# A change to a kernel

A Trainium2 kernel in raw Bass. Each change is traced through the code before it is run; then its result is given, and at the end why.

## The inputs

From the reference program:

~~~python
kernel_name = 'mk_flamingo_gated_d4_seqx_r8_b4f111'
~~~

The reference program's inputs, by name, type and shape:

~~~text
x: float32 [16, 128, 128]
ctx_1024: float32 [16, 128, 128]
mask_BxS2_bk0: bool [16, 128]
mask_Bx1xSxS2_ik1: int32 [16, 1, 128, 128]
mask_Bx1x1xS2_ik0: int32 [16, 1, 1, 128]
g_xattn: float32 [4]
g_ffn: float32 [4]
L0_xattn_ln_x_g: float32 [128]
L0_xattn_ln_x_b: float32 [128]
L0_xattn_ln_l_g: float32 [128]
L0_xattn_ln_l_b: float32 [128]
L0_xattn_q_gamma: float32 [64]
L0_xattn_k_gamma: float32 [64]
L0_xattn_W_q: float32 [128, 128]
L0_xattn_W_kv: float32 [128, 256]
L0_xattn_W_out: float32 [128, 128]
L0_xattn_b_out: float32 [128]
L0_ffn_gate_weight: float32 [16, 128]
L0_ffn_expert_up: float32 [16, 128, 64]
L0_ffn_expert_down: float32 [16, 64, 128]
L0_ffn_shared_up: float32 [128, 256]
L0_ffn_shared_down: float32 [256, 128]
L1_xattn_Wq: float32 [128, 1024]
L1_xattn_Wk: float32 [128, 1024]
L1_xattn_Wv: float32 [128, 1024]
L1_xattn_Wo: float32 [1024, 128]
L1_xattn_bo: float32 [128]
L1_ffn_W_fc: float32 [512, 128]
L1_ffn_b_fc: float32 [512]
L1_ffn_A_fc: float32 [16, 128]
L1_ffn_B_fc: float32 [512, 16]
L1_ffn_W_proj: float32 [128, 512]
L1_ffn_b_proj: float32 [128]
L1_ffn_A_proj: float32 [16, 512]
L1_ffn_B_proj: float32 [128, 16]
L2_xattn_Wq: float32 [128, 128]
L2_xattn_bq: float32 [128]
L2_xattn_Wk: float32 [128, 128]
L2_xattn_bk: float32 [128]
L2_xattn_Wv: float32 [128, 128]
L2_xattn_bv: float32 [128]
L2_xattn_Wo: float32 [128, 128]
L2_xattn_bo: float32 [128]
L2_ffn_gate_w: float32 [8, 128]
L2_ffn_expert_w: float32 [8, 128, 128]
L2_ffn_expert_b: float32 [8, 128]
L2_ffn_combine_w: float32 [128, 128]
L3_xattn_wq: float32 [128, 128]
L3_xattn_bq: float32 [128]
L3_xattn_wk: float32 [128, 128]
L3_xattn_bk: float32 [128]
L3_xattn_wv: float32 [128, 128]
L3_xattn_bv: float32 [128]
L3_xattn_wo: float32 [128, 128]
L3_xattn_bo: float32 [128]
L3_ffn_gate_weight: float32 [32, 128]
L3_ffn_e_score_correction_bias: float32 [32]
L3_ffn_experts_gate_up: float32 [32, 128, 128]
L3_ffn_experts_down: float32 [32, 128, 64]
L3_ffn_shared_gate_w: float32 [128, 128]
L3_ffn_shared_up_w: float32 [128, 128]
L3_ffn_shared_down_w: float32 [128, 128]
~~~

## The kernel

This version passes the check below. Parts that the changes do not touch are left out, as marked.

~~~python
import concourse.bass as bass
from concourse import mybir
from contextlib import ExitStack
F32 = mybir.dt.float32
BF16 = mybir.dt.bfloat16
I32 = mybir.dt.int32
U8 = mybir.dt.uint8
ALU = mybir.AluOpType
ACT = mybir.ActivationFunctionType
AX = mybir.AxisListType
P = 128
NB = 16
T = NB * P
GB = 4
NG = NB // GB
GT = GB * P
# ... lines 17 to 31 left out
class Kernel:
    def __init__(self, nc, ctx, dram, out):
        self.nc, self.ctx, self.dram, self.out = nc, ctx, dram, out
        self.psum = ctx.enter_context(nc.psum_tensor("psum", [P, 8, 512], F32))
        self.bank = [self.psum[:, i, :] for i in range(8)]
        sb = self.sb
        self.x = sb("x", [P, T])
        self.xnt = sb("xnt", [P, T])
        self.ctx_tok = sb("ctx_tok", [P, T])
        self.ctxt = sb("ctxt", [P, T])
        self.big = [sb(f"big{i}", [P, T]) for i in range(3)]
        self.negb = sb("negb", [P, T])
# ... lines 44 to 51 left out
        self.pick = sb("pick", [P, 8, P], BF16)
# ... lines 53 to 60 left out
        self.mv = sb("mv", [P, NB * 2])
# ... lines 62 to 71 left out
    def sb(self, name, shape, dt=F32):
        return self.ctx.enter_context(self.nc.sbuf_tensor(name, shape, dt))
    def sem(self, name):
        one = self.nc.alloc_semaphore(name)
# ... lines 76 to 78 left out
        self.own, made = [], []
# ... lines 80 to 106 left out
        for one in self.own:
# ... lines 108 to 110 left out
    def turned_masks(self):
        spare = self.mask2[:, :].bitcast(BF16)
# ... lines 113 to 115 left out
        for g, to in enumerate(self.turned_masks()[1:], 1):
# ... lines 117 to 119 left out
    def full_mask_rows(self, b, g):
        mask = self.turned_masks()[g]
        for r in range(4):
            of, to = slice(32 * r, 32 * r + 32), (r + g) % 4
# ... lines 124 to 148 left out
    def __init__(self, tensor, scalar, vector, gpsimd, sync, ready, added=None, over=None):
        self.tensor, self.scalar, self.vector, self.gpsimd, self.sync = tensor, scalar, vector, gpsimd, sync
        self.ready, self.added, self.over = ready, added, over
def in_turn(programs):
    for n, one in enumerate(programs):
# ... lines 154 to 161 left out
    def __init__(self, k, at=0):
        self.k, self.at = k, at
# ... lines 164 to 191 left out
def place_weights(k):
    for n, width in WEIGHTS.items():
        k.w[n] = {"g3": k.ctx_tok, "u3": k.big[1]}.get(n) or k.sb("w_" + n, [P, width])
# ... lines 195 to 198 left out
    k.loaded = {n: k.sem(n + "_loaded") for n in ("x", "second_x", "ctx", "second_ctx", "first", "mask", "xt", "ctxt", "rows")}
def first_loads(k, sp):
    d, half = k.dram, T // 2
# ... lines 202 to 206 left out
    sp.dma_start(k.mask0[:, :], d["mask0"]).then_inc(k.loaded["mask"], 16)
    sp.dma_start(k.ctx_tok[:, 0:half], d["ctx"][:, 0:half]).then_inc(k.loaded["ctx"], 16)
    sp.dma_start(k.ctx_tok[:, half:T], d["ctx"][:, half:T]).then_inc(k.loaded["second_ctx"], 16)
    sp.dma_start(k.xnt[:, :], d["xt"]).then_inc(k.loaded["xt"], 16)
    sp.dma_start(k.ctxt[:, :], d["ctxt"]).then_inc(k.loaded["ctxt"], 16)
    sp.dma_start(k.rows[:, :], d["rows"]).then_inc(k.loaded["rows"], 16)
    sp.dma_start(k.w["wo0"][:, :], d["wo0"]).then_inc(k.loaded["rows"], 16)
def constants(k, pool, made):
    pool.memset(k.ident[:, :], 0.0).then_inc(made, 1)
    pool.memset(k.headmask8[:, :], 1.0).then_inc(made, 1)
    pool.memset(k.ones8[:, :, :], 0.0).then_inc(made, 1)
    pool.memset(k.minus_half[:, :], -0.5)
    pool.wait_ge(made, 3)
    pool.affine_select(out=k.ident[:, :], in_=k.ident[:, :], compare_op=ALU.not_equal, fill=1.0,
                       base=0, pattern=[[-1, P]], channel_multiplier=1).then_inc(made, 1)
    m = k.headmask8[:, :]
    pool.affine_select(out=m, in_=m, compare_op=ALU.is_ge, fill=0.0, base=0, pattern=[[-8, 16]],
                       channel_multiplier=1).then_inc(made, 1)
    pool.wait_ge(made, 5)
    pool.affine_select(out=m, in_=m, compare_op=ALU.is_ge, fill=0.0, base=7, pattern=[[8, 16]],
                       channel_multiplier=-1).then_inc(made, 1)
# ... lines 228 to 230 left out
class NormalisedTail:
    def __init__(self, k, a, S, out, per):
        self.k, self.S, self.out, self.per = k, S, out, per
        self.xn = a.take(2 * P * per, "p (n c) -> p n c", n=2)
        self.mv = k.mv[:, :].rearrange("p (b two) -> p b two", two=2)
        self.var, self.r, self.t, self.nr, self.nm = (k.rstd[:, n * NB:(n + 1) * NB] for n in range(5))
        self.links = 0
    def link(self, pool, ins):
# ... lines 239 to 248 stand in the diff
        self.link(pool, pool.tensor_tensor(t, t, var, ALU.mult))
# ... lines 250 to 256 stand in the diff
        if n >= 2:
            act.wait_ge(S["turned"], n - 1)
        for i in range(self.per):
# ... lines 260 to 265 stand in the diff
        pe.wait_ge(S["normed"], n + 1)
        if n:
            pe.wait_ge(S["kept"], n)
        for i in range(self.per):
            mm = pe.transpose(self.out(n)[:, i * P:(i + 1) * P], self.xn[:, n % 2, i * P:(i + 1) * P],
                              self.k.ident[:, :])
        mm.then_inc(S["turned"], 1)
    def keep(self, act, n):
        S, w = self.S, self.per * P
        act.wait_ge(S["turned"], n + 1)
        act.activation(self.k.xnt[:, n * w:(n + 1) * w], self.out(n)[:, 0:w], ACT.Copy)\
           .then_inc(S["kept"], 1)
def latent_attention(k):
    nc, bank, psum = k.nc, k.bank, k.psum
# ... lines 280 to 283 left out
    own_w, other_w = a.take(384), a.take(256)
    own_b, other_b = a.take(384), a.take(256)
    bn = a.take(2 * NB * 6, "p (n c) -> p n c", c=6)
    var, std, root, t, far = (a.take(2 * NB) for _ in range(5))
    sq = a.take(2 * 384, "p (n c) -> p n c", n=2)
    sums, norm, nt = (a.take(6 * NB) for _ in range(3))
    qt = a.take(2 * P, "p (n c) -> p n c", n=2)
    kt = a.take(2 * 256, "p (n c) -> p n c", n=2)
    prob = a.take(2 * 512, "p (n c) -> p n c", n=2)
    probt = a.take(2 * 512, "p (n c) -> p n c", n=2)
    nmax, shift, rsum, rinv = (a.take(4, "p (n h) -> p n h", n=2) for _ in range(4))
    ot = a.take(2 * P, "p (n c) -> p n c", n=2)
    bn_new = a.take(6)
    wq, wkv, wo = (k.w[n] for n in ("wq0", "wkv0", "wo0"))
    mask = k.negb[0:1, :].bitcast(BF16)[:, 0:(NB + 1) * P].rearrange("p (b c) -> p b c", c=P)
    S = {n: k.sem("a0_" + n) for n in
         ("ident", "made", "mask", "gained", "centred", "set", "stats", "rooted", "gates", "fixed", "proj", "put", "sq",
# ... lines 301 to 311 stand in the diff
    def sync(sp):
        first_loads(k, sp)
        load_weights(k, sp, [0, 1, 2, 3])
        yield
        yield
    def tensor(pe):
        def weights():
            pe.wait_ge(S["gained"], 6)
            pe.wait_ge(S["made"], 1)
# ... lines 321 to 323 left out
                pe.matmul(bank[2][:, c * P:(c + 1) * P], shifts[:, 0, :], w, start=True, stop=True)
            pe.matmul(bank[3][:, 0:256], shifts[:, 1, :], wkv[:, :], start=True, stop=True).then_inc(S["centred"], 1)
        def project(n):
            of = slice(n * P, (n + 1) * P)
# ... lines 328 to 343 stand in the diff
                pe.wait_ge(S["tq"], n)
# ... lines 345 to 415 stand in the diff
            act.wait_ge(k.loaded["first"], 48)
            act.wait_ge(S["ident"], 6)
            for at, w, gain in ((0, wkv[:, P:2 * P], "ln_l_g"), (P, wq[:, :], "ln_l_g"), (2 * P, wkv[:, 0:P], "ln_l_g"),
                                (3 * P, wkv[:, :], "ln_x_g")):
                act.activation(gained[:, at:at + w.shape[1]], w, ACT.Copy, scale=k.col(gain)).then_inc(S["gained"], 1)
            for n, name in enumerate(("ln_l_b", "ln_x_b")):
                act.activation(shifts[:, n, :], k.ident[:, :], ACT.Identity, scale=0.0, bias=k.col(name))\
                   .then_inc(S["gained"], 1)
            act.wait_ge(S["centred"], 1)
            act.activation(own_w, bank[0][:, 0:384], ACT.Copy).then_inc(S["set"], 1)
            act.activation(other_w, bank[1][:, 0:256], ACT.Copy).then_inc(S["set"], 1)
            act.wait_ge(S["centred"], 2)
            act.activation(own_b, bank[2][:, 0:384], ACT.Copy).then_inc(S["set"], 1)
            act.activation(other_b, bank[3][:, 0:256], ACT.Copy).then_inc(S["set"], 1)
        def square(n):
            act.wait_ge(S["put"], n + 1)
            if n >= 2:
                act.wait_ge(S["sum"], n - 1)
            act.activation(sq[:, n % 2, :], slot(n)[:, 128:512], ACT.Square).then_inc(S["sq"], 1)
        def exponential(n):
            act.wait_ge(S["shift"], n + 1)
            if n >= 2:
# ... lines 438 to 444 stand in the diff
        def keep_weights(n):
            act.wait_ge(S["pturn"], n + 1)
            if n >= 2:
                act.wait_ge(S["pv"], n - 1)
            act.activation(probt[:, n % 2, :], bank[6][:, :], ACT.Copy).then_inc(S["pt"], 1)
        def keep_turned(n):
            act.wait_ge(S["turn"], n + 1)
            if n == 0:
                act.wait_ge(S["fixed"], 1)
            if n >= 2:
                act.wait_ge(S["score"], n - 1)
            act.activation(qt[:, n % 2, :], bank[3][:, 0:P], ACT.Copy, scale=k.col("q_gamma"))
            act.activation(kt[:, n % 2, :], bank[3][:, P:3 * P], ACT.Copy).then_inc(S["tq"], 1)
        def keep_gathered(n):
# ... lines 459 to 461 left out
            act.activation(ot[:, n % 2, :], bank[7][:, 0:P], ACT.Copy).then_inc(S["o"], 1)
        weights()
        act.wait_ge(k.loaded["mask"], 16)
        act.wait_ge(S["mask"], 2)
        act.activation(mask[:, 0:NB, :].rearrange("p b c -> p (b c)"), k.mask0[:, :], ACT.Identity, scale=-MASKED,
                       bias=k.floor[0:1, :]).then_inc(S["mask"], 1)
        act.wait_ge(S["stats"], 7)
        act.activation(std, var, ACT.Sqrt).then_inc(S["rooted"], 1)
        act.wait_ge(k.loaded["rows"], 32)
# ... lines 471 to 494 stand in the diff
        def link(ins):
            stats[0] += 1
            ins.then_inc(S["stats"], 1)
            dve.wait_ge(S["stats"], stats[0])
        def masks():
            dve.wait_ge(S["ident"], 6)
            dve.tensor_scalar(centre, k.ident[:, :], 1.0 / P, None, ALU.subtract).then_inc(S["made"], 1)
            dve.tensor_reduce(k.headmask4[:, :], k.headmask8[:, :].rearrange("p (g i) -> p i g", g=4), AX.X,
                              ALU.add).then_inc(S["made"], 1)
            dve.tensor_reduce(k.pick8[:, :], k.ident[:, :].rearrange("p (m j) -> p j m", j=8), AX.X, ALU.add)\
               .then_inc(S["made"], 1)
            dve.wait_ge(S["made"], 3)
            dve.tensor_copy(k.pick[:, :, :], k.pick8[:, :].unsqueeze(2).broadcast_to([P, 8, P])).then_inc(S["made"], 1)
        def roots():
            for n in range(2 * NB):
                if n % 8 == 0:
                    dve.wait_ge(k.loaded[("x", "second_x", "ctx", "second_ctx")[n // 8]], 16)
                src, b = (k.x, k.ctx_tok)[n // NB], n % NB
                ins = dve.bn_stats(bn[:, n, :], src[:, b * P:(b + 1) * P])
            link(ins)
# ... lines 515 to 523 left out
            link(dve.reciprocal(root, std))
            link(dve.tensor_tensor(t, root, root, ALU.mult))
            link(dve.tensor_tensor(t, t, var, ALU.mult))
            link(dve.tensor_scalar(t, t, -0.5, 1.5, ALU.mult, ALU.add))
            link(dve.tensor_tensor(root, root, t, ALU.mult))
        def gated():
# ... lines 530 to 533 left out
            dve.tensor_scalar(wo[:, :], wo[:, :], k.gate[:, 0:1], None, ALU.mult)
            for name in ("bq2", "bq3"):
                dve.tensor_scalar(k.col(name), k.col(name), 8.0 ** -0.5, None, ALU.mult)
            dve.scalar_tensor_tensor(out=k.col("q_gamma"), in0=k.col("q_gamma"), scalar=0.125, in1=k.col("k_gamma"),
                                     op0=ALU.mult, op1=ALU.mult).then_inc(S["fixed"], 1)
        def put(n):
            dve.wait_ge(S["proj"], n + 1)
            if n == 0:
# ... lines 542 to 550 stand in the diff
            dve.wait_ge(S["sq"], n + 1)
            dve.tensor_reduce(sums[:, 6 * n:6 * n + 6], sq[:, n % 2, :].rearrange("p (h c) -> p h c", c=64), AX.X,
# ... lines 553 to 559 stand in the diff
            dve.tensor_tensor(shift[:, n % 2, :], nmax[:, n % 2, :], norm[:, 6 * n:6 * n + 2], ALU.mult)\
               .then_inc(S["shift"], 1)
        def total(n):
            dve.wait_ge(S["exp"], n + 1)
            dve.reciprocal(rinv[:, n % 2, :], rsum[:, n % 2, :]).then_inc(S["inv"], 1)
        def residual_of(n):
            xb = k.x[:, n * P:(n + 1) * P]
            if n % GB == 0:
# ... lines 568 to 577 stand in the diff
            dve.wait_ge(S["stated"], 2 * n + 1)
            dve.bn_aggr(k.mv[:, 2 * n:2 * n + 2], bn_new).then_inc(S["stated"], 1)
        masks()
        roots()
        yield
        for s in range(STEPS):
# ... lines 584 to 587 left out
            if 0 <= s - 7 < NB:
                residual_of(s - 7)
            if 0 <= s - 6 < NB:
                total(s - 6)
            if s < NB:
# ... lines 593 to 598 stand in the diff
        def link(ins):
            done[0] += 1
            ins.then_inc(S["rms"], 1)
            pool.wait_ge(S["rms"], done[0])
        def norms(p):
            of = slice(12 * p, 12 * p + 12)
            pool.wait_ge(S["sum"], 2 * p + 2)
            link(pool.tensor_scalar(sums[:, of], sums[:, of], 1.0 / 64, 1e-16, ALU.mult, ALU.max))
            link(pool.tensor_tensor(norm[:, of], sums[:, of], k.minus_half[:, 0:12], ALU.pow))
            link(pool.tensor_tensor(nt[:, of], norm[:, of], norm[:, of], ALU.mult))
            link(pool.tensor_tensor(nt[:, of], nt[:, of], sums[:, of], ALU.mult))
            link(pool.tensor_scalar(nt[:, of], nt[:, of], -0.5, 1.5, ALU.mult, ALU.add))
            link(pool.tensor_tensor(norm[:, of], norm[:, of], nt[:, of], ALU.mult))
        def keys(n):
            kn = slot(n)[:, 256:512].rearrange("p (h c) -> p h c", c=64)
            pool.tensor_tensor(kn, kn, norm[:, 6 * n + 2:6 * n + 6].unsqueeze(2).broadcast_to([P, 4, 64]), ALU.mult)\
                .then_inc(S["key"], 1)
        def biased(g):
            xg = k.x[:, g * GT:(g + 1) * GT].rearrange("p (b c) -> p b c", b=GB)
            if g == 0:
                pool.wait_ge(S["fixed"], 1)
            pool.tensor_tensor(xg, xg, k.gated_bo[:, 4, :].unsqueeze(1).broadcast_to([P, GB, P]), ALU.add)\
                .then_inc(S["xb"], 1)
        constants(k, pool, S["ident"])
        pool.memset(mask[:, NB, :], 0.0).then_inc(S["mask"], 1)
        pool.memset(k.floor[:, :], MASKED).then_inc(S["mask"], 1)
        pool.memset(k.combt[:, :], 0.0)
        for piece in range(4):
            selector_piece(pool, k, 16, 64, S["sel"], piece)
        yield
        for s in range(STEPS):
            if s >= 2 and s % 2 == 0 and s < NB + 2:
                norms((s - 2) // 2)
                keys(s - 2)
# ... lines 633 to 643 stand in the diff
def small_head_attention(k, prev, tag, sub, names, bias_q, bias_k, bv, bo, mask_rows, set_mask, weights_of, selectors,
                         turn_mask=None):
    nc, bank, psum = k.nc, k.bank, k.psum
    a = Arena(k)
    qt = a.take(2 * GT, "p (n c) -> p n c", n=2)
    kt = a.take(2 * GT, "p (n c) -> p n c", n=2)
# ... lines 650 to 652 left out
    prob = a.take(2 * T, "p (n c) -> p n c", n=2)
    probt = a.take(4 * 512, "p (n c) -> p n c", n=4)
    nmax = a.take(2 * 16, "p (n h) -> p n h", n=2)
    rinv = a.take(P)
    ot = a.take(2 * P, "p (n c) -> p n c", n=2)
    bn = a.take(6)
    wq, wk, wv, wo = (k.w[n] for n in names)
    scale = 8.0 ** -0.5
    S = {n: k.sem(f"{tag}_" + n) for n in
         (*(("rotated",) if turn_mask else ()), "setup", "stepped", "zero", "proj", "k", "q", "v", "km", "vp", "score", "max", "sub", "exp", "turn", "pt", "pv",
          "inv", "on", "out", "added", "stated", "xb", "sel", "chain", "root", "normed", "turned", "kept")}
    after = NormalisedTail(k, a, S, lambda n: bank[4], 2)
# ... lines 665 to 667 left out
    def filled(b):
        return 3 + sum(fills(n) is not None for n in range(b))
# ... lines 670 to 672 left out
    def tensor(pe):
        def project(g, which, out):
            s = slice(g * GT, (g + 1) * GT)
            if which == 0:
                mm = pe.matmul(out[:, :], wk[:, :], k.ctxt[:, s], start=True, stop=True)
            elif which == 1:
                prev.ready(pe, g)
                mm = pe.matmul(out[:, :], wq[:, :], k.xnt[:, s], start=True, stop=True)
            else:
                for b in range(GB):
                    mm = pe.matmul(out[:, b * P:(b + 1) * P],
                                   k.ctxt[:, (g * GB + b) * P:(g * GB + b + 1) * P], wv[:, :],
                                   start=True, stop=True)
            mm.then_inc(S["proj"], 1)
        def score(b):
            c, q = b % 2, qt[:, (b // GB) % 2, (b % GB) * P:(b % GB + 1) * P]
            for half in range(2):
                if b:
                    pe.wait_ge(S["sub"], 2 * b - 1 + half)
                elif half:
                    prev.added(pe)
                    pe.wait_ge(S["v"], 1)
                for g in (2 * half, 2 * half + 1):
                    for rows, lhs, rhs in mask_rows(b, g):
                        pe.matmul(bank[g][rows, :].rearrange("p (i c) -> p i c", i=4), lhs,
                                  rhs.unsqueeze(1).broadcast_to([rhs.shape[0], 4, P]),
                                  start=True, stop=False, skip_group_check=True)
            pe.wait_ge(S["q"], b // GB + 1)
            pe.wait_ge(S["km"], b + 1)
            for g in range(4):
                r = slice(32 * g, 32 * g + 32)
                mm = pe.matmul(bank[g][:, :], q[r, :], km[r, c, :, :].rearrange("p i c -> p (i c)"),
                               start=False, stop=True, skip_group_check=True)
            mm.then_inc(S["score"], 1)
        def turn(b, g):
            n = 4 * b + g
            if g % 2 == 0:
                pe.wait_ge(S["exp"], 2 * b + g // 2 + 1)
            if g == 0 and b >= 6 and b % 2 == 0:
                pe.wait_ge(S["kept"], (b - 6) // 2 + 1)
            if n >= 2:
                pe.wait_ge(S["pt"], n - 1)
            for i in range(4):
                h = 4 * g + i
                mm = pe.transpose(bank[4 + g % 2][:, i * P:(i + 1) * P],
                                  prob[:, b % 2, h * P:(h + 1) * P], k.ident[:, :])
            mm.then_inc(S["turn"], 1)
        def gather(b):
# ... lines 721 to 723 left out
            for g in range(4):
                pe.wait_ge(S["pt"], 4 * b + g + 1)
# ... lines 726 to 736 left out
        def out(b, fills_before):
            pe.wait_ge(S["on"], b + 1)
            if b:
                pe.wait_ge(S["added"], b)
            pe.wait_ge(S["v"] if fills_before % 3 == 0 else S["k"] if fills_before % 3 == 1 else S["q"],
                       -(-fills_before // 3))
            pe.matmul(bank[7][:, 0:P], ot[:, b % 2, :], wo[:, :], start=True, stop=True)\
              .then_inc(S["out"], 1)
# ... lines 745 to 852 left out
    def vector(dve):
        gate = k.gate[:, sub:sub + 1]
        def residual_of(b):
            xb = k.x[:, b * P:(b + 1) * P]
# ... lines 857 to 869 left out
            dve.tensor_tensor(ot[:, b % 2, :], bank[6][:, 0:P], rinv, ALU.mult).then_inc(S["on"], 1)
# ... lines 871 to 904 left out
def wide_attention(k, prev, tag, out_t, loads):
    nc, bank, psum, sub = k.nc, k.bank, k.psum, 2
    a = Arena(k)
    qt = a.take(2 * 1024, "p (n c) -> p n c", n=2)
    kt = a.take(2 * 1024, "p (n c) -> p n c", n=2)
    v = a.take(2 * 1024, "p (n c) -> p n c", n=2)
    prob = a.take(2 * 2048, "p (n h c) -> p n h c", n=2, h=16)
    probt = a.take(4 * 512, "p (n c) -> p n c", n=4)
    nmax = a.take(32, "p (n h) -> p n h", n=2)
    rsum = a.take(32, "p (n h) -> p n h", n=2)
    rinv = a.take(32, "p (n h) -> p n h", n=2)
    bn = a.take(6)
    ot = k.big[2][:, :].rearrange("p (n c) -> p n c", n=2)
    wq, wk, wv, wo = (k.w[n] for n in ("wq1", "wk1", "wv1", "wo1"))
    S = {n: k.sem(f"{tag}_" + n) for n in
         ("xb", "fill", "fillv", "kq", "v", "score", "max", "sub", "exp", "sum", "inv", "norm", "turn",
          "pt", "pv", "ot", "out", "read", "stated", "chain", "root", "normed", "turned", "kept")}
    after = NormalisedTail(k, a, S, lambda n: bank[7], 1)
# ... lines 923 to 939 left out
    def tensor(pe):
# ... lines 941 to 951 left out
        def score(u, half):
            if u:
                pe.wait_ge(S["sub"], 2 * u - 1 + half)
            elif half:
                prev.added(pe)
            pe.wait_ge(S["kq"], 4 * u + 4)
            for c in range(4):
                for r in range(2):
                    rows, at = slice(64 * r, 64 * r + 64), half * 512 + c * P
                    mm = pe.matmul(bank[2 * half + r][:, c * P:(c + 1) * P], qt[rows, u % 2, at:at + P],
                                   kt[rows, u % 2, at:at + P], start=True, stop=True)
            mm.then_inc(S["score"], 1)
        def turn(u, half):
            pe.wait_ge(S["norm"], 2 * u + half + 1)
            for t in (2 * half, 2 * half + 1):
                if t == 0:
                    pe.wait_ge(S["v"], 2 * u + 2)
                elif t == 1 and u:
                    pe.wait_ge(S["ot"], 2 * u)
                elif t > 1:
                    pe.wait_ge(S["pt"], 4 * u + t - 1)
                for n in range(4):
                    c, r = 2 * t + n // 2, n % 2
                    mm = pe.transpose(bank[4 + t % 2][:, n * P:(n + 1) * P],
                                      prob[:, u % 2, 8 * half + 4 * r + c % 4, :], k.ident[:, :])
                mm.then_inc(S["turn"], 1)
# ... lines 978 to 994 left out
        def project(u):
            pe.wait_ge(S["ot"], 2 * u + 2)
            if u + 1 == U:
                pe.wait_ge(S["read"], u)
            for c in range(8):
                one, other = wo[:, c * P:(c + 1) * P], ot[:, u % 2, c * P:(c + 1) * P]
                if u >= NB:
                    one, other = other, one
                mm = pe.matmul(bank[6][:, 0:P], one, other, start=(c == 0), stop=(c == 7))
            mm.then_inc(S["out"], 1)
# ... lines 1005 to 1084 left out
    def scalar(act):
# ... lines 1086 to 1096 left out
        def keep_turned(u, t):
            act.wait_ge(S["turn"], 4 * u + t + 1)
            act.activation(probt[:, t, :], bank[4 + t % 2][:, :], ACT.Copy).then_inc(S["pt"], 1)
# ... lines 1100 to 1145 left out
    def vector(dve):
# ... lines 1147 to 1160 left out
            dve.tensor_reduce(rsum[:, u % 2, h], prob[:, u % 2, h, :], AX.X, ALU.add).then_inc(S["sum"], 1)
            dve.wait_ge(S["sum"], 2 * u + half + 1)
            dve.reciprocal(rinv[:, u % 2, h], rsum[:, u % 2, h]).then_inc(S["inv"], 1)
        def finish(u):
# ... lines 1165 to 1171 left out
            xb = k.x[:, tokens(u)]
# ... lines 1173 to 1202 left out
class Route:
    NONE, MARK = -3e38, 3e38
# ... lines 1205 to 1207 left out
        self.spread, self.at = spread, at
# ... lines 1209 to 1224 left out
        self.S = {n: k.sem(f"{tag}_" + n) for n in
                  ("logit", "st", "turn", "chain", "shift", "exp", "parts", "turn2", "comb", "stored")}
    def logits(self, pe, prev, groups):
        k, S = self.k, self.S
# ... lines 1229 to 1233 left out
    def turn(self, pe):
        k, S = self.k, self.S
        pe.wait_ge(S["st"], 1)
        for c in range(GB):
            mm = pe.transpose(k.bank[5][:, c * P:(c + 1) * P], self.st[:, c * P:(c + 1) * P], k.ident[:, :])
        mm.then_inc(S["turn"], 1)
    def turn_back(self, pe, n):
        k, S, rows = self.k, self.S, 3 * self.E
# ... lines 1242 to 1253 left out
    def scores(self, act):
        k, S = self.k, self.S
        act.wait_ge(S["logit"], NG)
        act.activation(self.st, k.bank[self.at][:, :], ACT.Sigmoid if self.kind == "sigmoid" else ACT.Copy)\
           .then_inc(S["st"], 1)
# ... lines 1259 to 1261 left out
    def keep(self, act, n):
        k, S, rows = self.k, self.S, 3 * self.E
        g, whole = self.turns[n]
        act.wait_ge(S["turn2"], n + 1)
        if whole:
            act.activation(k.chosen[0:self.E, g * GT:(g + 1) * GT], k.bank[7][0:self.E, :], ACT.Copy)\
               .then_inc(S["comb"], 1)
            return
        act.activation(k.combt[0:rows, g * GT:(g + 1) * GT], k.bank[7][0:rows, :], ACT.Copy)\
           .then_inc(S["comb"], 1)
    def choose(self, dve):
        k, S, E, G, best = self.k, self.S, self.E, self.G, self.best
# ... lines 1274 to 1282 left out
        def mark(marked, val, n, count):
            for b in range(NB):
                ins = dve.max(best[:, b, :], val[:, b, 0:n])
# ... lines 1286 to 1288 left out
            for b in range(NB):
                ins = dve.match_replace(marked[:, b, :], best[:, b, :], val[:, b, :], self.MARK)
            link(ins)
        def ranked(val, out, count, cmp, rank):
            for e in range(G):
                ins = dve.memset(rank[:, :, e:e + 1], float(G - 1 - e))
# ... lines 1295 to 1306 left out
        for c in range(GB):
            ins = dve.tensor_copy(s[:, c::GB, :], k.bank[5][:, c * P:(c + 1) * P]
# ... lines 1309 to 1321 left out
        else:
# ... lines 1323 to 1342 left out
            for b in range(0, NB, 4):
                ins = dve.tensor_tensor(v[:, b:b + 4, 0:E].rearrange("p t (g s) -> p t g s", s=gs),
# ... lines 1345 to 1359 left out
def feed_forward(k, prev, tag, sub, tiles, function, ahead, lags, one_down=False, routing=None, spare=(), bias=None,
                 requantise=None, joint=False, on_act=False, head=None):
    nc, bank = k.nc, k.bank
# ... lines 1363 to 1379 left out
    if not last_sub:
        tail = Arena(k, TAIL_AT)
        xn = tail.take(2 * GT, "p (n c) -> p n c", n=2)
        bn, mv = tail.take(6 * GB, "p (b c) -> p b c", b=GB), tail.take(2 * NB, "p (b c) -> p b c", b=NB)
# ... lines 1384 to 1395 left out
    S = {n: k.sem(f"{tag}_" + n) for n in names}
    weighted = [t[3] is not None for t in tiles]
    W = sum(weighted)
    def made(n):
# ... lines 1400 to 1402 left out
    B = len(up_banks)
    head = head or B
    y = (bank[6], bank[6] if second else bank[2])
    turned = bank[7]
# ... lines 1407 to 1423 left out
    def tensor(pe):
# ... lines 1425 to 1447 left out
        def down(n):
# ... lines 1449 to 1468 left out
            for b in range(GB):
                mm = pe.matmul(y[g % 2][:, b * P:(b + 1) * P], h[:, b * P:(b + 1) * P], tiles[j][4],
                               start=j == 0 and b == 0, stop=j == J - 1,
                               skip_group_check=True)
            mm.then_inc(S["down"], 1)
        def turn(g):
            pe.wait_ge(S["normed"], g + 1)
            if g:
                pe.wait_ge(S["kept"], g)
            for b in range(GB):
                mm = pe.transpose(turned[:, b * P:(b + 1) * P], xn[:, g % 2, b * P:(b + 1) * P],
                                  k.ident[:, :])
            mm.then_inc(S["turned"], 1)
# ... lines 1482 to 1513 left out
    def scalar(act):
# ... lines 1515 to 1525 left out
        def scale_group(g):
# ... lines 1527 to 1529 left out
            for b in range(GB):
                at = g * GB + b
                ins = act.activation(xn[:, g % 2, b * P:(b + 1) * P], k.x[:, at * P:(at + 1) * P], ACT.Identity,
                                     scale=rstd[:, at:at + 1], bias=shift[:, at:at + 1])
# ... lines 1534 to 1557 left out
    def vector(dve):
# ... lines 1559 to 1575 left out
            dve.tensor_tensor(h3[:, c % H, :], weights, ring[n % R], ALU.mult).then_inc(S["made"], 1)
# ... lines 1577 to 1583 left out
        def statistics(g):
            dve.wait_ge(S["added"], g + 1)
            for b in range(GB):
                ins = dve.bn_stats(bn[:, b, :], k.x[:, (g * GB + b) * P:(g * GB + b + 1) * P])
            ins.then_inc(S["stated"], 1)
            dve.wait_ge(S["stated"], g + 1)
            for b in range(GB):
                ins = dve.bn_aggr(mv[:, g * GB + b, :], bn[:, b, :])
            ins.then_inc(S["aggr"], 1)
        def normalise_group(g):
# ... lines 1594 to 1596 left out
            for b in range(GB):
                dst = xn[:, g % 2, b * P:(b + 1) * P]
                ins = dve.tensor_scalar(dst, k.x[:, (g * GB + b) * P:(g * GB + b + 1) * P],
# ... lines 1600 to 1617 left out
    def gpsimd(pool):
# ... lines 1619 to 1625 left out
        def reciprocal_root(n):
            g0, g1 = roots[n]
            done = [(6 if on_act else 5) * n]
            of = slice(g0 * GB, g1 * GB)
# ... lines 1630 to 1666 left out
    def sync(sp):
# ... lines 1668 to 1670 left out
        def keep_chosen(g):
            of = slice(g * GT, (g + 1) * GT)
# ... lines 1673 to 1703 left out
class Requantise:
    def __init__(self, k, a, bank):
        self.k, self.bank = k, bank
# ... lines 1707 to 1709 left out
        self.chain, self.peaked, self.reduced, self.lora = (
            k.sem("l1w_" + n) for n in ("chain", "peak", "reduced", "lora"))
        self.weights = (k.w["wfc"], k.w["wproj"])
        self.done = 0
    def link(self, dve, ins):
        self.done += 1
        ins.then_inc(self.chain, 1)
        dve.wait_ge(self.chain, self.done)
    def vector(self, dve, m):
        k, bank, q, step_size, per_step = self.k, self.bank, self.q, self.step_size, self.per_step
# ... lines 1720 to 1735 left out
        elif 11 <= m <= 22:
# ... lines 1737 to 1742 left out
            elif piece == 2:
                self.link(dve, dve.tensor_scalar(q, q, -128.0, 127.0, ALU.max, ALU.min))
            elif piece == 3:
                self.link(dve, dve.scalar_tensor_tensor(out=q, in0=q, scalar=step_size[:, n:n + 1],
                                                        in1=w[:, :], op0=ALU.mult, op1=ALU.subtract))
            elif piece == 4:
# ... lines 1749 to 1753 left out
    def tensor(self, pe, m):
        k, bank = self.k, self.bank
# ... lines 1756 to 1758 left out
        elif m == 9:
# ... lines 1760 to 1762 left out
        elif m == 13:
            pe.wait_ge(self.chain, 2)
            pe.matmul(bank[:, :], k.w["afc"][:, :], k.w["bfct"][:, :], start=True, stop=True).then_inc(self.lora, 1)
        elif m == 19:
            pe.wait_ge(self.chain, 10)
# ... lines 1768 to 1771 left out
def build(nc, dram, out):
    ctx = ExitStack()
    with ctx:
# ... lines 1775 to 1781 left out
        up1 = [(cut("wfc", j), k.cols[:, C_BFC + j:C_BFC + j + 1], None, None, cut("wproj", j)) for j in range(4)]
        up2 = [(cut("ew2", j), k.cols[:, C_EB + j:C_EB + j + 1], None, k.sels[:, j * P:(j + 1) * P],
                w["comb2"][:, :]) for j in range(8)]
        up3 = [(cut("g3", j), None, cut("u3", j), k.sels[:, j * P:(j + 1) * P], cut("down3", j)) for j in range(16)]
        up3 += [(w["sg3"][:, :], None, w["su3"][:, :], None, w["sd3"][:, :])]
# ... lines 1787 to 1793 stand in the diff
            return wide_attention(k, prev, "ab1", k.big[0], g3u3)
        def f1(prev):
            return feed_forward(k, prev, "f1", 3, up1, ACT.Gelu, ahead=2, lags=(1, 3, 4), on_act=True,
                                bias=k.gated_bo[:, 3, :])
        def a2(prev):
# ... lines 1799 to 1801 left out
        def f2(prev):
            return feed_forward(k, prev, "f2", 5, up2, ACT.Silu, ahead=12, lags=(4, 7, 8), on_act=True, one_down=True,
                                spare=(k.big[0], k.big[2], k.negb),
# ... lines 1805 to 1810 left out
        def f3(prev):
            return feed_forward(k, prev, "f3", 7, up3, ACT.Silu, ahead=16, lags=(0, 0, 0),
                                spare=(k.big[0], k.big[2], k.negb, k.ctxt),
# ... lines 1814 to 1870 left out
    row = np.concatenate([gates, a["L2_xattn_bv"], a["L3_xattn_bv"], a["L3_ffn_e_score_correction_bias"],
                          a["L2_xattn_bo"], a["L3_xattn_bo"], a["L1_xattn_bo"], a["L1_ffn_b_proj"],
                          a["L0_xattn_b_out"]])
# ... lines 1874 to 1889 left out
~~~

## The check

Each version is built for the chip and then run in the instruction-level simulator with its race detector on. The run must end, and the outputs must be finite and agree with the reference within bounds. A version can fail by a data race, a semaphore race, a deadlock, NaN or inf, wrong values, a read of memory that it has not written, or a refusal by the build. The simulator fills memory that was never written with NaN and refuses most reads of bytes that still belong to an earlier tile. The race detector takes semaphore waits and drains, with what follows from them, as order. Queue order serves between TensorE's matmuls and transposes, except in the row-tile case below; on another engine it does not order a compute instruction's write after an earlier compute instruction's read, whatever the distance. It also counts as data races, when nothing orders them, two engines on one PSUM bank and 32-partition quadrant, reads included; two matmuls from different row tiles of one tiling mode into one bank and quadrant; and two Pool instructions in which different Q7 cores both read or both write the same 16 partitions, the cores being counted from each operand's start partition. A wait on an engine's compute instruction covers its earlier compute instructions. Most reads of SBUF or PSUM bytes last written under another tensor's name are refused, padding included.

## Change 1, to the kernel above

~~~diff
--- before.py
+++ after.py
@@ -239,10 +239,11 @@
         self.links += 1
         ins.then_inc(self.S["chain"], 1)
         pool.wait_ge(self.S["chain"], self.links)
-    def root(self, pool, n):
-        S, of = self.S, slice(n * self.per, (n + 1) * self.per)
+    def root(self, pool, n, to=None):
+        to = to or n + 1
+        S, of = self.S, slice(n * self.per, to * self.per)
         var, r, t, nr, nm = (one[:, of] for one in (self.var, self.r, self.t, self.nr, self.nm))
-        pool.wait_ge(S["stated"], 2 * (n + 1) * self.per)
+        pool.wait_ge(S["stated"], 2 * to * self.per)
         self.link(pool, pool.tensor_scalar(var, self.mv[:, of, 1], LN_EPS, None, ALU.add))
         self.link(pool, pool.tensor_tensor(r, var, self.k.minus_half[:, of], ALU.pow))
         self.link(pool, pool.tensor_tensor(t, r, r, ALU.mult))
@@ -250,7 +251,7 @@
         self.link(pool, pool.tensor_scalar(t, t, 0.5, -1.5, ALU.mult, ALU.add))
         self.link(pool, pool.tensor_tensor(nr, r, t, ALU.mult))
         pool.tensor_scalar(r, nr, -1.0, None, ALU.mult)
-        pool.tensor_tensor(nm, self.mv[:, of, 0], nr, ALU.mult).then_inc(S["root"], 1)
+        pool.tensor_tensor(nm, self.mv[:, of, 0], nr, ALU.mult).then_inc(S["root"], to - n)
     def scale(self, act, n):
         S = self.S
         act.wait_ge(S["root"], n + 1)
@@ -260,6 +261,16 @@
             b = n * self.per + i
             ins = act.activation(self.xn[:, n % 2, i * P:(i + 1) * P], self.k.x[:, b * P:(b + 1) * P], ACT.Identity,
                                  scale=self.r[:, b:b + 1], bias=self.nm[:, b:b + 1])
+        ins.then_inc(S["normed"], 1)
+    def scale_last(self, dve, n):
+        S = self.S
+        dve.wait_ge(S["root"], n + 1)
+        dve.wait_ge(S["turned"], n - 1)
+        dve.wait_ge(S["normed"], n)
+        for i in range(self.per):
+            b = n * self.per + i
+            ins = dve.tensor_scalar(self.xn[:, n % 2, i * P:(i + 1) * P], self.k.x[:, b * P:(b + 1) * P],
+                                    self.r[:, b:b + 1], self.nm[:, b:b + 1], ALU.mult, ALU.add)
         ins.then_inc(S["normed"], 1)
     def turn(self, pe, n):
         S = self.S
@@ -301,11 +312,14 @@
           "sum", "rms", "key", "turn", "tq", "score", "max", "shift", "exp", "inv", "pturn", "pt", "pv", "o", "out",
           "half", "added", "stated", "xb", "sel", "chain", "root", "normed", "turned", "kept")}
     after = NormalisedTail(k, a, S, lambda n: bank[6] if n < 6 else bank[4], 2)
-    STEPS, LAST = NB + 7, NB + 5
-    def root_step(p):
-        return 2 * p + (9 if p < 6 else 8)
-    def turn_step(p):
-        return root_step(p) + (2 if p < 5 else 1)
+    STEPS = NB + 7
+    ROOTS = {11: (0, 2), 15: (2, 4), 17: (4, 5), 19: (5, 6), 20: (6, 7)}
+    SCALES = {12: 0, 13: 1, 16: 2, 17: 3, 18: 4, 20: 5, 21: 6}
+    TURNS = {13: 0, 14: 1, 17: 2, 18: 3, 19: 4, 20: 5, 21: 6}
+    def scores(n, h):
+        return bank[4 + n % 2][:, 256 * h:256 * h + 256]
+    def projected(n, h):
+        return bank[7][:, P:2 * P] if n == NB - 1 and h else bank[2][:, h * P:(h + 1) * P]
     def slot(n):
         n %= 9
         return k.big[n // 3][:, n % 3 * 640:n % 3 * 640 + 640]
@@ -328,16 +342,12 @@
             if n == 0:
                 pe.wait_ge(k.loaded["xt"], 16)
                 pe.wait_ge(S["set"], 4)
-            elif n >= 2:
-                pe.wait_ge(S["put"], n - 1)
-            pe.matmul(bank[n % 2][:, 0:384], k.xnt[:, of], own_w, start=True, stop=True)
+            else:
+                pe.wait_ge(S["put"], n)
+            pe.matmul(bank[0][:, 0:384], k.xnt[:, of], own_w, start=True, stop=True)
             if n == 0:
                 pe.wait_ge(k.loaded["ctxt"], 16)
-            else:
-                pe.wait_ge(S["put"], n)
-            if n >= 7:
-                pe.wait_ge(S["half"], n - 6)
-            pe.matmul(bank[2][:, 0:256], k.ctxt[:, of], other_w, start=True, stop=True).then_inc(S["proj"], 1)
+            pe.matmul(bank[1][:, 0:256], k.ctxt[:, of], other_w, start=True, stop=True).then_inc(S["proj"], 1)
         def turn(n):
             pe.wait_ge(S["key"], n + 1)
             if n:
@@ -345,71 +355,78 @@
             for to, at in enumerate((128, 384, 256)):
                 mm = pe.transpose(bank[3][:, to * P:(to + 1) * P], slot(n)[:, at:at + P], k.ident[:, :])
             mm.then_inc(S["turn"], 1)
-        def score(n):
-            if n == 0:
-                pe.wait_ge(S["mask"], 3)
-                pe.wait_ge(S["made"], 4)
-            else:
-                pe.wait_ge(S["exp"], n)
-            for h in range(2):
-                pe.matmul(bank[4 + h][:, 0:256].rearrange("p (i c) -> p i c", i=2), k.pick[0:1, 0, :],
-                          mask[:, n::NB - n, :][:, 0:2, :], start=True, stop=False)
-            pe.wait_ge(S["tq"], n + 1)
-            for h in range(2):
-                r = slice(64 * h, 64 * h + 64)
-                mm = pe.matmul(bank[4 + h][:, 0:256], qt[r, n % 2, :], kt[r, n % 2, :], start=False, stop=True)
-            mm.then_inc(S["score"], 1)
+        def score(n, h):
+            if h == 0:
+                if n == 0:
+                    pe.wait_ge(S["mask"], 3)
+                    pe.wait_ge(S["made"], 4)
+                elif n >= 2:
+                    pe.wait_ge(S["exp"], n - 1)
+                for i in range(2):
+                    pe.matmul(scores(n, i).rearrange("p (i c) -> p i c", i=2), k.pick[0:1, 0, :],
+                              mask[:, n::NB - n, :][:, 0:2, :], start=i == 0, stop=False, skip_group_check=True)
+                pe.wait_ge(S["tq"], n + 1)
+            r = slice(64 * h, 64 * h + 64)
+            mm = pe.matmul(scores(n, h), qt[r, n % 2, :], kt[r, n % 2, :], start=False, stop=h == 1,
+                           skip_group_check=True)
+            if h == 1:
+                mm.then_inc(S["score"], 1)
         def turn_weights(n):
             pe.wait_ge(S["exp"], n + 1)
             if n:
                 pe.wait_ge(S["pt"], n)
-            if n >= 6 and n % 2 == 0:
-                pe.wait_ge(S["kept"], (n - 6) // 2 + 1)
-            elif n == NB - 1:
-                pe.wait_ge(S["kept"], 6)
+            before = sum(step < n + 6 for step in TURNS)
+            if before:
+                pe.wait_ge(S["kept"], before)
             for c in range(4):
                 mm = pe.transpose(bank[6][:, c * P:(c + 1) * P], prob[:, n % 2, c * P:(c + 1) * P], k.ident[:, :])
             mm.then_inc(S["pturn"], 1)
         def gather(n):
             pe.wait_ge(S["pt"], n + 1)
             if n:
-                pe.wait_ge(S["added"], n)
+                pe.wait_ge(S["o"], n)
             for half, at in enumerate((512, 0)):
                 for h in range(2):
                     mm = pe.matmul(bank[7][64 * h:64 * h + 64, 0:P], slot(n)[:, at + 64 * h:at + 64 * h + 64],
                                    probt[:, n % 2, (2 * h + half) * P:(2 * h + half + 1) * P],
                                    start=half == 0, stop=half == 1, skip_group_check=True)
             mm.then_inc(S["pv"], 1)
-        def out(n):
-            pe.wait_ge(S["o"], n + 1)
-            pe.wait_ge(S["put"], min(NB, n + 7))
-            if n == 0:
-                pe.wait_ge(S["fixed"], 1)
-            for h in range(2):
-                r, y = slice(64 * h, 64 * h + 64), (bank[2][:, 256:384], bank[7][:, P:2 * P])[h]
-                mm = pe.matmul(y, ot[r, n % 2, :], wo[r, :], start=True, stop=True)
-            mm.then_inc(S["out"], 1)
+        def out(n, h):
+            if h == 0:
+                pe.wait_ge(S["o"], n + 1)
+                if n == 0:
+                    pe.wait_ge(S["fixed"], 1)
+                    pe.wait_ge(S["set"], 4)
+                else:
+                    pe.wait_ge(S["added"], n)
+            r = slice(64 * h, 64 * h + 64)
+            mm = pe.matmul(projected(n, h), ot[r, n % 2, :], wo[r, :], start=True, stop=True)
+            if h == 1:
+                mm.then_inc(S["out"], 1)
         weights()
         yield
         for s in range(STEPS):
-            if s == LAST:
-                yield
             if 0 <= s - 4 < NB:
                 turn(s - 4)
+            if 0 <= s - 7 < NB:
+                out(s - 7, 0)
             if 0 <= s - 6 < NB:
                 turn_weights(s - 6)
             if 0 <= s - 7 < NB:
-                out(s - 7)
-            if s < NB:
+                out(s - 7, 1)
+            if 6 <= s < NB:
                 project(s)
             if 0 <= s - 4 < NB:
-                score(s - 4)
-            if 0 <= s - 6 < NB:
+                score(s - 4, 0)
+            if s < 6:
+                project(s)
+            elif s - 6 < NB:
                 gather(s - 6)
-            for p in range(NB // 2 - 1):
-                if s == turn_step(p):
-                    pe.wait_ge(S["pt"], min(NB, s - 5))
-                    after.turn(pe, p)
+            if 0 <= s - 4 < NB:
+                score(s - 4, 1)
+            if s in TURNS:
+                after.turn(pe, TURNS[s])
+        yield
         after.turn(pe, NB // 2 - 1)
     def scalar(act):
         def weights():
@@ -438,7 +455,7 @@
                 act.wait_ge(S["pturn"], n - 1)
                 act.wait_ge(S["inv"], n - 1)
             for h in range(2):
-                ins = act.activation(prob[:, n % 2, 256 * h:256 * h + 256], bank[4 + h][:, 0:256], ACT.Exp,
+                ins = act.activation(prob[:, n % 2, 256 * h:256 * h + 256], scores(n, h), ACT.Exp,
                                      scale=norm[:, 6 * n + h:6 * n + h + 1], bias=shift[:, n % 2, h:h + 1],
                                      accum_out=rsum[:, n % 2, h:h + 1])
             ins.then_inc(S["exp"], 1)
@@ -471,24 +488,21 @@
         act.activation(k.gate[:, :], k.rows[:, R_G:R_G + 8], ACT.Tanh).then_inc(S["gates"], 1)
         yield
         for s in range(STEPS):
-            for p in range(NB // 2 - 1):
-                if s == turn_step(p) + 1:
-                    after.keep(act, p)
-            if s == LAST:
-                yield
+            if s - 1 in TURNS:
+                after.keep(act, TURNS[s - 1])
+            if 0 <= s - 4 < NB:
+                keep_turned(s - 4)
+            if 0 <= s - 6 < NB:
+                keep_weights(s - 6)
             if 0 <= s - 1 < NB:
                 square(s - 1)
-            if 0 <= s - 4 < NB:
-                keep_turned(s - 4)
             if 0 <= s - 5 < NB:
                 exponential(s - 5)
             if 0 <= s - 6 < NB:
-                keep_weights(s - 6)
                 keep_gathered(s - 6)
-            for p in range(NB // 2 - 1):
-                if s == root_step(p) + 1:
-                    after.scale(act, p)
-        after.scale(act, NB // 2 - 1)
+            if s in SCALES:
+                after.scale(act, SCALES[s])
+        yield
         after.keep(act, NB // 2 - 1)
     def vector(dve):
         stats = [0]
@@ -542,9 +556,9 @@
                 dve.wait_ge(S["set"], 4)
             if n >= 9:
                 dve.wait_ge(S["pv"], n - 8)
-            dve.scalar_tensor_tensor(out=slot(n)[:, 0:384], in0=bank[n % 2][:, 0:384], scalar=root[:, n:n + 1],
+            dve.scalar_tensor_tensor(out=slot(n)[:, 0:384], in0=bank[0][:, 0:384], scalar=root[:, n:n + 1],
                                      in1=own_b, op0=ALU.mult, op1=ALU.add)
-            dve.scalar_tensor_tensor(out=slot(n)[:, 384:640], in0=bank[2][:, 0:256],
+            dve.scalar_tensor_tensor(out=slot(n)[:, 384:640], in0=bank[1][:, 0:256],
                                      scalar=root[:, NB + n:NB + n + 1], in1=other_b, op0=ALU.mult, op1=ALU.add)\
                .then_inc(S["put"], 1)
         def squares(n):
@@ -553,7 +567,7 @@
                               ALU.add).then_inc(S["sum"], 1)
         def maximum(n):
             dve.wait_ge(S["score"], n + 1)
-            dve.tensor_reduce(nmax[:, n % 2, :], psum[:, 4:6, 0:256], AX.X, ALU.max, negate=True).then_inc(S["max"], 1)
+            dve.tensor_reduce(nmax[:, n % 2, :], psum[:, 4 + n % 2, :].rearrange("p (h c) -> p h c", h=2), AX.X, ALU.max, negate=True).then_inc(S["max"], 1)
             if n >= 2:
                 dve.wait_ge(S["exp"], n - 1)
             dve.wait_ge(S["max"], n + 1)
@@ -568,10 +582,10 @@
                 dve.wait_ge(S["xb"], n // GB + 1)
             dve.wait_ge(S["out"], n + 1)
             dve.wait_ge(S["inv"], n + 1)
-            dve.scalar_tensor_tensor(out=xb, in0=bank[2][:, 256:384], scalar=rinv[:, n % 2, 0:1], in1=xb, op0=ALU.mult,
+            dve.scalar_tensor_tensor(out=xb, in0=projected(n, 0), scalar=rinv[:, n % 2, 0:1], in1=xb, op0=ALU.mult,
                                      op1=ALU.add).then_inc(S["half"], 1)
             dve.wait_ge(S["half"], n + 1)
-            dve.scalar_tensor_tensor(out=xb, in0=bank[7][:, P:2 * P], scalar=rinv[:, n % 2, 1:2], in1=xb, op0=ALU.mult,
+            dve.scalar_tensor_tensor(out=xb, in0=projected(n, 1), scalar=rinv[:, n % 2, 1:2], in1=xb, op0=ALU.mult,
                                      op1=ALU.add).then_inc(S["added"], 1)
             dve.wait_ge(S["added"], n + 1)
             dve.bn_stats(bn_new, xb).then_inc(S["stated"], 1)
@@ -593,6 +607,7 @@
                 put(s)
             if s == 0:
                 gated()
+        after.scale_last(dve, NB // 2 - 1)
         yield
     def gpsimd(pool):
         done = [0]
@@ -633,11 +648,10 @@
                 keys(s - 1)
             if s % 2 == 1 and s < 2 * NG:
                 biased(s // 2)
-            for p in range(NB // 2 - 1):
-                if s == root_step(p):
-                    after.root(pool, p)
-        yield
-        after.root(pool, NB // 2 - 1)
+            if s in ROOTS:
+                after.root(pool, *ROOTS[s])
+        after.root(pool, NB // 2 - 1, NB // 2)
+        yield
     def ready(eng, g):
         eng.wait_ge(S["kept"], 2 * g + 2)
     return Stage(tensor, scalar, vector, gpsimd, sync, ready)
@@ -1787,7 +1801,7 @@
         g3u3 = [(w["g3"], dram["g3"]), (w["u3"], dram["u3"])]
         def f0(prev):
             return feed_forward(k, prev, "f0", 1, up0, ACT.Silu, ahead=24, lags=(1, 3, 4), requantise=Requantise,
-                                head=6, spare=(k.ctx_tok, *k.big, k.negb),
+                                head=5, spare=(k.ctx_tok, *k.big, k.negb),
                                 routing=dict(E=16, groups=4, top_groups=2, top=4, kind="sigmoid", gate_w=w["gate0"],
                                              factor=2.5, at=3))
         def ab1(prev):
~~~

### Trace

1. Hunks in order.
   - `root` takes `to`: one chain covers blocks `n*per` to `to*per`, waits `stated >= 2*to*per`, and increments `root` by `to - n`.
   - New `scale_last` on Vector writes `xn[:, n % 2]` and increments `normed`.
   - `ROOTS`, `SCALES`, `TURNS` replace the step formulas. `scores(n, h)` lies in bank 4 + n%2, `projected` in bank 2, or bank 7 for the last half.
   - `project`: banks 0 and 1, instead of n%2 and 2.
   - `score` is split by half, with both heads in one bank. `turn_weights`, `gather` and `out` get new waits, and the tensor loop a new order.
   - Scalar: new order, `scores` as input, the last `scale` removed. Vector: new banks, `scale_last` added. Pool: `ROOTS`, with the last root before the yield.
   - `f0`: `head=6` becomes `head=5`.

2. `root` by hand. The pairs (0,2), (2,4), (4,5), (5,6), (6,7), and then (7,8), raise `root` to 2, 4, 5, 6, 7, 8. The waits on `stated` are 8, 16, 20, 24, 28, 32. Vector adds two per block, so 32 is reached after block 15. `minus_half[:, of]` is at most 4 wide at (0,2), columns 0 to 4, and (7,8) uses columns 14 to 16 as before. Does an increment of 2 upset a wait? `scale(n)` waits for `root >= n+1`, and all increments come from Pool in a chain. Closed.

3. Scalar's `scale` for n = 0..6 at steps 12, 13, 16, 17, 18, 20, 21, and `keep` at TURNS + 1: steps 14, 15, 18, 19, 20, 21, 22. `scale(n)` waits `turned >= n-1`: scale(2) at 16 needs turn 0 at step 13, scale(5) at 20 needs turned 4 (turn 3, step 18), scale(6) at 21 needs turned 5 (turn 4, step 19). Each precedes its need.

4. `scale_last(7)` waits `root >= 8`, `turned >= 6`, `normed >= 7`. Slot 7%2 = 1 was last read by turn 5, which makes turned 6. `normed >= 7` orders its increment after Scalar's. Scale 6 writes slot 0. Operands are SBUF fp32 with [P,1] scalars, legal on Vector. `rstd` comes from Pool before `root` = 8. Pool's last `root` waits only on `stated` 32, issued earlier on Vector, and it stands before Pool's yield while Vector's wait stands before Vector's yield. No cycle. The preceding Pool write of `r` is not the incrementing instruction, but a wait on the later one covers it.

5. `project` by hand. n=0 waits `set >= 4`, which Scalar raises after reading banks 0 to 3. n>=1 waits `put >= n`, which follows both Vector reads for n-1. Banks 0 and 1 have no other user in the loop. Does the second matmul stay safe? It has the same wait, since `put` is on the second Vector read and covers the first. Closed.

6. `score`. Bank 4 + n%2 holds 2 x 256 = 512 fp32 columns. The mask for head 0 has `start=True` and clears bank bits; head 1's mask has `start=False`, finds clear bits at columns 256 to 511, and overwrites. The q·k matmuls then accumulate. Row tiles: q·k for h=0 uses rows 0 to 63 and h=1 uses rows 64 to 127, both writing the same bank and all quadrants. Two matmuls from different row tiles of one tiling mode into one bank and quadrant are a race, unless something orders them. In the earlier version they went to banks 4 and 5. What now stands between `score(n, 0)` and `score(n, 1)`?

7. Between them on TensorE: for s < 6, `project(s)`; for s >= 6, `gather(s - 6)`. At s=4, n=0: score(0,0), project(4), score(0,1). project(4) waits `put >= 4`, an event from Vector following proj(3), which was issued at step 3 before score(0,0). That wait does not cover the h=0 matmul. However project(4) is a full 128-row matmul; the question is whether a full-array matmul between row tiles orders them. Different tiling mode (128 rows) occupies all row groups; the Trainium skill's PSUM page says collisions concern different row tiles of one tiling mode, and its TensorE page says matmuls start and complete in program order. A full-row matmul must use both row groups, so it cannot overlap the earlier tile in the way two disjoint row groups do. The interleaving is evidently what the split relies on.

8. Test that in every step. s=4, 5: project(4), project(5), full K=128. s=6..19: gather(s-6), whose matmuls take `slot(n)[:, ...]` with all 128 partitions as the stationary operand, outputs at column tiles 0 and 64, so K=128 with 64 columns. This spans both row groups. s=19 is the last score (n=15), with gather(13). So each pair has full-row matmuls between.

9. The other row-tiled pair is `out(n, 0)` and `out(n, 1)`. Rows 0 to 63 go to bank 2 and rows 64 to 127 to bank 2 columns 128 to 255 for n < 15. Between them stands `turn_weights(s - 6)` with n = s-6, four full transposes, for s = 7..21. At s=22 (n=15) s-6 = 16 and it is absent, and there `projected(15, 1)` is bank 7. That exception matches the hazard exactly. out(15,0) to bank 2 follows out(14,1) in bank 2 at step 21, with project absent but gather(15), turn 6 (transposes) between. Also out(n,1) to out(n+1,0): full-row `turn` or `gather` lies between. At s=7..: out(0,1), project(7) or gather.

10. Cross-row neighbours in bank 4 + n%2: mask matmuls use K=1 at partition 0 (row tile 0 of 32 rows), then q·k h=0 with rows 0 to 63 in another mode and overlapping row group 0. The next q·k h=1 is already separated. Score(n+2,0)'s mask after score(n,1) has steps between, plus `exp >= n+1`. Closed.

11. `start=True` in bank 2: out(n,0) and out(n,1) each clear the bank's bits, but neither accumulates; data of the other remains. WAR: out(n,0) waits `added >= n`, covering both reads of n-1. out(0,0) waits `set >= 4`, for bank 2's read of own_b. `projected(15, 1)` in bank 7 columns 128 to 255 after gather(15) at step 21: its reader Scalar's `keep_gathered(15)` signals `o` 16, and out(15,0) waits for it. Gather waits `o >= n`, and no Vector read of bank 7 exists earlier.
   Vector reading bank 2 half 0 while TensorE writes half 1? Vector waits `out >= n+1`, raised by h=1. Closed.

12. Exp and maximum: Vector reads bank 4+n%2 after `score`; Scalar reads after `shift`, which follows `max`. score(n+2,0) waits `exp >= n+1`; `exp` follows Vector's read. `scores` for n<->n+1 use different banks. The rearranged view gives [P, 2, 256] to a [P,2] output, legal. `qt[:, n%2]` reuse: keep_turned waits `score >= n-1`, raised by h=1.

13. Tail banks. `after.turn(n)` writes bank 6 for n<6, bank 4 for n = 6 and 7. Turn 6 at s=21: bank 4's last scores are n=14, exp(14) at Scalar step 19. turn 6 waits `normed >= 7`, and scale 6 is Scalar step 21, after exp. Turn 0 at s=13 after turn_weights(7): bank 6 is read by keep_weights(7), `pt` 8. The explicit `pt` wait is gone. `normed >= 1` comes from Scalar's step 12, after keep_weights(6) only. But gather(7) at s=13 waits `pt >= 8` before turn 0. At s=14, 17..20 gather(s-6) likewise waits `pt >= s-5`. So removed wait is supplied.

14. `turn_weights(n)` waits `kept >= before`, with steps strictly before n+6. s=14: before=1, keep 0 runs at Scalar step 14 first, ahead of keep_weights. s=18: before = 3 (13, 14, 17). Scalar keep(2) at 18 opens the step. s=21: before 6, keep 5 at 21 opens it. No cycle: Scalar's keep(5) needs turned 6, done at TensorE 20. scale(5) at Scalar 20 needs root 6: stated 24, blocks 0 to 11. Vector's residual 11 is at step 18. Good. Turn 5 at TensorE 20 follows. scale(6) at 21 needs stated 28, block 13 at Vector step 20, needing out(13) at TensorE 20. TURNS 6 at 21 follows.
   Early: scale(0) at Scalar 12 needs stated 16, block 7? `2*to*per` with to=2, per=2 is 8, and `stated` gains 2 per block, so blocks 0 to 3, at Vector step 10. scale(2) at 16 needs 16, blocks 0 to 7, Vector step 14. All fine.

15. Scalar order: keep_turned(s-4), keep_weights(s-6), square, exponential. keep_weights(s-6) needs turn_weights at TensorE s, needing exp(s-6), Scalar step s-1. turn_weights stands after out(s-7,0), which needs `o` of s-7 and `added` s-7, both earlier steps. square(s-1) needs `put` s: Vector step s-1. TensorE score(s-4,0) needs `tq`, and gather needs `pt`, both before Scalar's waits. keys for n=s-4 precede. No cycle.

16. Stage boundary. Turn 7 now follows the last TensorE yield, writes bank 4 after `kept >= 7`. f0 gets `head=5`; the list of its up banks is left out. Bank 4 belongs to turn 6/7, banks 2 and 7 to out(15), so whether f0's head reaches one of them depends on the left-out list. Formerly 6. Vector's last reads of bank 2 and 7 precede `root` 8, but TensorE's overlapping f0 matmuls need f0's own waits, which are left out; reads of `xnt` wait `ready`. That ordering cannot be settled from the printed lines.

17. Weighing: the riskiest new access is the pair of row tiles in one bank, closed by `project`/`gather`/`turn_weights` between halves and by the bank 7 exception at n=15. The residual risk is that treatment and f0's hidden head banks. The forecast is a pass.

Verdict before the run: it passes the check (chance of passing: 70 in 100).

### Result

The version failed with a data race.

~~~text
PsumBankConflict: PSUM bank conflict (core 0): PE WRITE(psum) and the earlier PE WRITE(psum) both use PSUM bank 4, partitions 0-31, and nothing orders them: the earlier instruction is PE instruction #20 and engine PE is only synchronized with PE instructions through #17. PSUM collision: two Tensor Engine matmuls from different row tiles (stationary operands at SBUF partitions 0 and 64, tiling mode 64x128) write the same PSUM bank quadrant (partitions 0-127 and 0-127) without ordering. The PE array runs different row tiles of one tiling mode concurrently; on trn2 this is NRT error 1004 (PSUM_COLLISION) at 4 or more fp32 columns per matmul and silently wrong sums at 1-2 columns.
Prior Instruction I-83 :  PE Matmult wait:S[a0_tq]>=1 out=[dt.float32@psum_set+2048:[[4096, 128], [1, 256]]] in=[dt.float32@work_set+3968:[[13312, 64], [1, 256]], dt.float32@work_set+3712:[[13312, 64], [1, 128]]] start_tensor_calc=False stop_tensor_calc=False tile_size=(64, 128) tile_position=(0, 0) 
Current Instruction I-87 :  PE Matmult out=[dt.float32@psum_set+2304:[[4096, 128], [1, 256]]] in=[dt.float32@work_set+855936:[[13312, 64], [1, 256]], dt.float32@work_set+855680:[[13312, 64], [1, 128]]] start_tensor_calc=False stop_tensor_calc=True tile_size=(64, 128) tile_position=(64, 0)  update:S[a0_score]++1
~~~

## Trying a fix

Step 6 raises the right hazard and step 7 excuses it wrongly. I-83 is `score(0, 0)`, at tile position (0, 0); I-87 is `score(0, 1)`, at (64, 0). Offsets 2048 and 2304 are columns 0 and 256 of bank 4, which `scores(n, h)` now gives to both heads. `project(4)` stands between them, but neither its place in the queue nor its `put` wait makes TensorE wait for I-83, PE #20; PE is synchronized only through #17. The repair can supply a wait on a completion after the first half. `project` raises `proj`, and from n = 2 `gather(n - 2)` raises `pv`, both after that half. The same slip stands in `out`: bank 2 takes both row tiles for n < 15, with only `turn_weights(n + 1)` between, which raises `pturn`.

~~~diff
--- before.py
+++ after.py
@@ -368,4 +368,6 @@
                 pe.wait_ge(S["tq"], n + 1)
             r = slice(64 * h, 64 * h + 64)
+            if h == 1:
+                pe.wait_ge(S["proj" if n < 2 else "pv"], n + 5 if n < 2 else n - 1)
             mm = pe.matmul(scores(n, h), qt[r, n % 2, :], kt[r, n % 2, :], start=False, stop=h == 1,
                            skip_group_check=True)
@@ -401,4 +403,6 @@
                     pe.wait_ge(S["added"], n)
             r = slice(64 * h, 64 * h + 64)
+            if h == 1 and n < NB - 1:
+                pe.wait_ge(S["pturn"], n + 2)
             mm = pe.matmul(projected(n, h), ot[r, n % 2, :], wo[r, :], start=True, stop=True)
             if h == 1:
~~~

Each new wait names an increment of a TensorE instruction queued between the two halves, so its completion covers the first half. At step n + 4 the counts are `proj` n + 5 or `pv` n - 1; at step n + 7 `pturn` is n + 2. Every counted increment is already queued, so no cycle arises, and no semaphore is added. The main remaining risk is a second fault around the left-out banks of `f0` with `head=5`; a pass is likelier than not. Chance of passing: 77 in 100.

The patched version passed the check.

The run confirms the cause: with the waits on `proj` and `pv` the race on bank 4 is gone. The patched version was not run on a chip. The patch cures the fault, with a little more order than needed: each second half that got a wait now waits for the matmuls or transposes queued between to finish. No run tested the `pturn` wait in `out` alone; its need follows from the check's rule, since no wait in `turn_weights(n + 1)` covers `out(n, 0)`. A wait was not the only possible repair: separate banks, as before the change, would also remove the hazard.

## Why change 1 failed

The deciding rule comes from the check's statement: TensorE queue order serves "except in the row-tile case below", so two matmuls from different row tiles of one tiling mode into one bank and quadrant need a wait or an explicit drain that puts the earlier one's completion before the second, directly or through another engine. Before the change separate banks protected both pairs: the heads of `score` had `bank[4 + h]`, and the halves of `out` had banks 2 and 7.

The Trainium skill's PSUM page says that such unsynchronised writes collide on trn2. The runs do not settle whether full-row matmuls between them hold the second back on silicon, so harm here is unclear.

The trace in hindsight. Step 7 went wrong. It closed step 6's question with "A full-row matmul must use both row groups, so it cannot overlap the earlier tile" and "evidently what the split relies on". The TensorE page's program-order statement was used against the check's own exception, which grants nothing to a matmul standing between. Looking for a wait by TensorE on its own completion, of the first half or of a later matmul or transpose, would have decided it: none stood between the halves.

Step 8 repeated the argument for every step. Step 9 used it for `out` and read the bank 7 case at n = 15 as confirmation, though bank 7 protects only n = 15 and orders nothing for the smaller n. For `out(n, 1)` before `out(n + 1, 0)` the real closing line is `pe.wait_ge(S["added"], n)`, not the full-row matmuls. Step 10's "already separated" falls with step 7, and so does step 17's "closed by `project`/`gather`/`turn_weights` between halves".

To carry over. When a change puts matmuls from different row tiles of one tiling mode into one PSUM bank and quadrant, look for a wait or a drain that puts the earlier one's completion, or that of a later TensorE matmul or transpose, before the second matmul, directly or through another engine; do not count a full-row matmul between them as that order by itself.
